# A change to a kernel

A Trainium2 kernel in raw Bass. Each change is traced through the code before it is run; then its result is given, and at the end why.

## The inputs

From the reference program:

~~~python
kernel_name = 'mk_gnn_resnorm_d2_gnn_r8_069c86'
~~~

The reference program's inputs, by name, type and shape:

~~~text
x: float32 [1250, 512]
src: int32 [21250]
dst: int32 [21250]
L0_gnn_W: float32 [512, 512]
L0_gnn_a: float32 [1024, 1]
L0_gnn_base_w: float32 [512, 512]
L0_gnn_spline_w: float32 [512, 512, 8]
L1_gnn_W1: float32 [512, 512]
L1_gnn_b1: float32 [512]
L1_gnn_W2: float32 [512, 512]
L1_gnn_b2: float32 [512]
L1_gnn_gamma: float32 [512]
L1_gnn_beta: float32 [512]
~~~

## The kernel

This version passes the check below. Parts that the changes do not touch are left out, as marked.

~~~python
import concourse.bass as bass
from concourse import mybir
from contextlib import ExitStack
F32 = mybir.dt.float32
R32 = mybir.dt.float32r
F16 = mybir.dt.float16
U16 = mybir.dt.uint16
I32 = mybir.dt.int32
ALU = mybir.AluOpType
ACT = mybir.ActivationFunctionType
AX = mybir.AxisListType
N = 1250
F = 512
P = 125
J = N // P
FT = F // 128
E = 21250
KC = E // P
CPB = KC // J
SLACK = 2
NB = 6
CH = 3
W = 418
NP = CH * W
EROWS = 85
EH = KC // EROWS
NS = 8
GRID_STEP = 2.0 / 5
GRID_0 = -3 * GRID_STEP - 1.0
SLOPE = 0.2
ABSENT = 1e30
EPS = 1e-5
HALF = J // 2
HW = HALF * P
STEPS = FT * (NS + 1)
IOTA = N + 2 * P
def at_least(eng, sem, value):
    if isinstance(value, int) and value <= 0:
        return
    eng.wait_ge(sem, value)
class CountingSemaphores:
    def __init__(self, sem, kind):
        self.onehot_ready = sem(kind + "_onehot_ready")
        self.chunks_summed = sem(kind + "_chunks_summed")
        self.block_taken = sem(kind + "_block_taken")
        self.turned = sem(kind + "_turned")
        self.turn_taken = sem(kind + "_turn_taken")
        self.masked = sem(kind + "_masked")
        self.max_ready = sem(kind + "_max_ready")
def pipeline(steps, *parts):
    for slot in range(-max(lead for lead, _ in parts), steps):
        for lead, part in parts:
            if 0 <= slot + lead < steps:
                part(slot + lead)
def gnn_kernel(nc, x, src, dst, W0, a0, base_w, spline_w, W1, b1, W2, b2, gamma, beta, out):
    ctx = ExitStack()
    with ctx:
        def keep(name, shape, dt):
            return ctx.enter_context(nc.sbuf_tensor(name, shape, dt))
        def region(name, size, *lives):
            made = []
            for life in lives:
                with ExitStack() as stack:
                    made += [stack.enter_context(nc.sbuf_tensor(*t)) for t in life]
            keep(name, [128, size // 4], F32)
            return made
        def sem(name):
            return ctx.enter_context(nc.semaphore(name))
        x_f = keep("x_f", [P, J, F], F32)
        crc = keep("crc", [P, J, NP], U16)
        ident = keep("ident", [128, 128], F32)
        ones = keep("ones", [128, 128], F32)
        ones_r = keep("ones_r", [128, 128], R32)
        ec = keep("ec", [P, 2, KC + 4], F32)
        st = keep("st", [P, 2, J], F32)
        wa = keep("wa", [128, 2, FT], F32)
# ... lines 77 to 85 left out
        stats = keep("stats", [P, J, 6], F32)
        mv = keep("mv", [P, J, 2], F32)
        rstd = keep("rstd", [P, J], F32)
        bstats = keep("bstats", [128, FT, CH, 6], F32)
        bmv = keep("bmv", [128, FT, 2], F32)
        bsc = keep("bsc", [128, FT, 2], F32)
        (oh_src, oh_dst, stage, iota, w_st,
         raw0, base0, raw1, base1, w1h, w1l, w2h, w2l) = region(
            "place_1", 36864,
            [("oh_src", [P, NB, NP], F16), ("oh_dst", [P, NB, 2 * P], F16), ("stage", [P, NP], F32),
             ("iota", [P, IOTA], F16), ("w_st", [128, FT, F], F32)],
            [("raw0", [128, FT, 1024], F32), ("base0", [128, FT, 128], F32),
             ("raw1", [128, FT, 1024], F32), ("base1", [128, FT, 128], F32)],
            [("w1h", [128, FT, F], R32), ("w1l", [128, FT, F], R32),
             ("w2h", [128, FT, F], R32), ("w2l", [128, FT, F], R32)])
        (dgn, ct, vb, ab, bb, sb_, w12, a1) = region(
            "place_2", 25088,
            [("dgn", [P, 2, J, P], F32)],
            [("ct", [P, J, NP], U16)],
            [("vb", [128, 2, HW], F32), ("ab", [128, 3, HW], F32), ("bb", [128, 2, HW], F32),
             ("sb_", [128, 3, HW], F32)],
            [("w12", [128, 2, FT, F], F32), ("a1", [128, FT, W], F32)])
        (pen, tm, t_b, wk, ph, pl, wh, wl, bh, bl, a1h, a1l, ch, ch2, cl) = region(
            "place_3", 20096,
# ... lines 110 to 115 left out
        (s_b, zm_b, m_b, u_b, cb, hh, hl) = region(
            "place_4", 15072,
            [("s_b", [P, NP], F32), ("zm_b", [P, NP], F32), ("m_b", [P, NP], F32)],
            [("u_b", [128, 2, HW], F32), ("cb", [128, 3, HW], F32)],
            [("hh", [128, FT, W], R32), ("hl", [128, FT, W], R32)])
        (xh, xl, raw2, base2, raw3, base3, x1h, x1l) = region(
            "place_5", 40960,
            [("xh", [P, J, F], R32), ("xl", [P, J, F], R32)],
            [("raw2", [128, FT, 1024], F32), ("base2", [128, FT, 128], F32),
             ("raw3", [128, FT, 1024], F32), ("base3", [128, FT, 128], F32)],
            [("x1h", [P, J, F], R32), ("x1l", [P, J, F], R32)])
        (e_i, e_f, a_row, dga, junk, lob, hib, viol, agg, zt) = region(
            "place_6", 20096,
            [("e_i", [EROWS, 2, EH * P], I32), ("e_f", [EROWS, 2, EH * P], F32),
             ("a_row", [1, 2 * F], F32), ("dga", [128, 2, FT, 128], F32), ("junk", [128, 2, F], F32),
             ("lob", [P, KC + 18], F32), ("hib", [P, KC + 18], F32), ("viol", [P, KC + 2], F32)],
            [("agg", [128, FT, NP], F32)],
            [("zt", [128, FT, NP], F32)])
        raws = [raw0, raw1, raw2, raw3]
        bases = [base0, base1, base2, base3]
        ps = ctx.enter_context(nc.psum_tensor("ps", [128, 8, 512], F32))
        edges_in = sem("edges_in"); x_in = sem("x_in"); w_in = sem("w_in"); a_in = sem("a_in")
        cols_in = sem("cols_in"); raw_in = [sem(f"raw{i}_in") for i in range(FT)]; w12_in = sem("w12_in")
        consts = sem("consts"); consts_v = sem("consts_v"); edges_f = sem("edges_f"); edges_t = sem("edges_t")
        edges_ready = sem("edges_ready")
        a_wide = sem("a_wide"); wa_ready = sem("wa_ready"); dga_ready = sem("dga_ready")
        wa_wide = sem("wa_wide"); st_ready = sem("st_ready"); dgn_ready = sem("dgn_ready")
        st_wide = sem("st_wide"); st_rows = sem("st_rows"); viol_step = sem("viol_step")
        viol_sum = sem("viol_sum"); flag_ready = sem("flag_ready")
        x_hi_ready = sem("x_hi_ready"); x_lo_ready = sem("x_lo_ready")
        fast, slow = CountingSemaphores(sem, "fast"), CountingSemaphores(sem, "slow")
        mx_ready = sem("mx_ready"); zm_step = sem("zm_step"); zm_wide = sem("zm_wide")
        zm_row = sem("zm_row"); m_row = sem("m_row"); diag_added = sem("diag_added")
        low = sem("low"); leaky = sem("leaky"); shifted = sem("shifted"); exped = sem("exped")
        p_ready = sem("p_ready"); p_hi = sem("p_hi"); p_lo = sem("p_lo"); p_used = sem("p_used")
        den_step = sem("den_step"); rden_ready = sem("rden_ready"); den_sum = sem("den_sum"); agg_ready = sem("agg_ready")
# ... lines 152 to 164 left out
        PSW = [(3 * par, 3 * par + 3) for par in range(2)]
        def wide(par):
            return ps[0:P, PSW[par][0]:PSW[par][1], 0:W]
        def rows(t):
            return t.rearrange("p (c w) -> p c w", w=W)
        ROUNDS = ((0, 4), (4, 8), (8, J))
        def turn_block(pe, sems, b, r0, apart=1):
            at_least(pe, sems.block_taken, b + 1)
            for r, (lo, hi) in enumerate(ROUNDS):
                bank = 6 + (r0 + r) % 2
                at_least(pe, sems.turn_taken, 3 * b + r - apart)
                for n, rt in enumerate(range(lo, hi)):
                    last = pe.transpose(ps[0:P, bank, n * P:(n + 1) * P], stage[:, rt * P:(rt + 1) * P],
                                        ident[0:P, 0:P])
                last.then_inc(sems.turned, 1)
        def take_block(act, sems, b, summed, par):
            at_least(act, sems.chunks_summed, summed)
            at_least(act, sems.turned, 3 * b)
            act.activation(rows(stage[:, :]), wide(par), ACT.Copy)
            act.activation(ct[:, bass.ds(b, 1), :].rearrange("p o (c w) -> p (o c) w", w=W), wide(par),
                           ACT.Copy).then_inc(sems.block_taken, 1)
        def take_turned(act, sems, b, r0):
            for r, (lo, hi) in enumerate(ROUNDS):
                bank = 6 + (r0 + r) % 2
                at_least(act, sems.turned, 3 * b + r + 1)
                bankv = ps[0:P, bank, 0:(hi - lo) * P].rearrange("p (n c) -> p n c", c=P)
                act.activation(crc[:, lo:hi, bass.ds(b * P, P)], bankv, ACT.Copy)
                if r == 0:
                    at_least(act, sems.masked, b)
                act.activation(pen[:, lo:hi, :], bankv, ACT.Relu, bias=absent[0:P, :],
                               scale=-ABSENT).then_inc(sems.turn_taken, 1)
        def mask_block(pool, sems, b):
            at_least(pool, sems.turn_taken, 3 * (b + 1))
            at_least(pool, sems.max_ready, b)
            trow = t_b[:, bass.ds(b * P, P)].rearrange("p (o c) -> p o c", o=1).broadcast_to([P, J, P])
            pool.tensor_tensor(tm[:, :, :], trow, pen[:, :, :], ALU.subtract).then_inc(sems.masked, 1)
        def max_block(dve, sems, b):
            at_least(dve, sems.masked, b + 1)
            dve.tensor_reduce(mxb[:, :, bass.ds(b, 1)], tm[:, :, :], AX.X, ALU.max).then_inc(sems.max_ready, 1)
        def chunk_free(b, m):
            if m >= NB:
                return CPB * b + m - NB + 3
            if isinstance(b, int) and b == 0:
                return (0, 0, 0, 0, 1, 2)[m]
            before = (12, 13, 14, 15, 16, 11)[m]
            return CPB * (b - 1) + before + 3
        def each_pair(eng, body):
            body(0, True, False)
            with eng.Fori(1, J // 2 - 1) as i:
                body(i, False, False)
            body(J // 2 - 1, False, True)
        FIRST_SLOT = 4
        SUMMED = KC + SLACK
        def widths(c):
            return min(W, N - c * W)
        def chunk(c):
            return slice(c * W, (c + 1) * W)
        def diagonal(dve, diag, col, p, tiles):
            eye = ident[0:p, 0:p].rearrange("p (o c) -> p o c", o=1).broadcast_to([p, tiles, p])
            val = col.rearrange("p (t o) -> p t o", o=1).broadcast_to([p, tiles, p])
            return dve.tensor_tensor(diag, eye, val, ALU.mult)
        def layer_stats(dve, ready, stat, var, h):
            for j in range(h * HALF, (h + 1) * HALF):
                dve.wait_ge(ready, j + 1)
                dve.bn_stats(stats[:, j, :], x_f[:, j, :]).then_inc(stat, 1)
            for j in range(h * HALF, (h + 1) * HALF):
                dve.wait_ge(stat, j + 1)
                dve.bn_aggr(mv[:, j, :], stats[:, j, :]).then_inc(var, 1)
        def layer_std(act, var, std, h):
            act.wait_ge(var, (h + 1) * HALF)
            act.activation(rstd[:, h * HALF:(h + 1) * HALF], mv[:, h * HALF:(h + 1) * HALF, 1], ACT.Sqrt,
                           bias=eps[0:P, :]).then_inc(std, 1)
        def layer_scale(dve, std, step, ready, h):
            half = slice(h * HALF, (h + 1) * HALF)
            dve.wait_ge(std, h + 1)
            dve.reciprocal(rstd[:, half], rstd[:, half]).then_inc(step, 1)
            dve.wait_ge(step, h + 1)
            for j in range(h * HALF, (h + 1) * HALF):
                dve.tensor_scalar(x_f[:, j, :], x_f[:, j, :], mv[:, j, 0:1], rstd[:, j:j + 1],
                                  ALU.subtract, ALU.mult).then_inc(ready, 1)
        def skip_first(part):
            return lambda q: part(q) if q else None
        def spline(q):
            return q - q // (NS + 1) - 1
        def is_silu(q):
            return q % (NS + 1) == 0
        def each_block(eng, body):
            body(0)
            with eng.Fori(1, J) as b:
                body(b)
        block = ctx.enter_context(nc.Block())
        @block.sync
        def _(sp):
            for i, v in enumerate((src, dst)):
                sp.dma_start(e_i[:, i, :], v.rearrange("(q w) -> q w", w=EH * P)).then_inc(edges_in, 16)
            sp.dma_start(a_row[:, :], a0.rearrange("n o -> o n")).then_inc(a_in, 16)
            sp.dma_start(w_st[:, :, :], W0.rearrange("(t p) o -> p t o", p=128)).then_inc(w_in, 16)
            sp.dma_start(x_f[:, :, :], x.rearrange("(j p) f -> p j f", p=P)).then_inc(x_in, 16)
            for i, v in enumerate((b1, b2, gamma, beta)):
                sp.dma_start(cols[:, i, :], v.rearrange("(t p) -> p t", p=128),
                             allow_slow_non_contiguous=True
                             ).then_inc(cols_in, 16)
            sw = spline_w.rearrange("(t p) i c -> p t (i c)", p=128)
            bw = base_w.rearrange("(t p) i -> p t i", p=128)
            def load_raw(it):
                sp.dma_start(raws[it][:, :, :], sw[:, :, it * 1024:(it + 1) * 1024]).then_inc(raw_in[it], 16)
                sp.dma_start(bases[it][:, :, :], bw[:, :, it * 128:(it + 1) * 128]).then_inc(raw_in[it], 16)
            sp.wait_ge(zm_row, 1)
            load_raw(0)
            load_raw(1)
            sp.wait_ge(p_used, CH * J)
            load_raw(2)
            load_raw(3)
            sp.wait_ge(basis_lo, 2 * STEPS)
            for i, v in enumerate((W1, W2)):
                sp.dma_start(w12[:, i, :, :], v.rearrange("(t p) o -> p t o", p=128)).then_inc(w12_in, 16)
            ov = out.rearrange("(j p) f -> p j f", p=P)
            for h in range(2):
                sp.wait_ge(out_ready, (h + 1) * HALF)
                sp.dma_start(ov[:, h * HALF:(h + 1) * HALF, :],
                             x_f[:, h * HALF:(h + 1) * HALF, :]).then_inc(stored, 16)
            sp.wait_ge(stored, 32)
        @block.gpsimd
        def _(pool):
            pool.memset(ident[:, :], 0.0).then_inc(consts, 1)
            pool.memset(ones[:, :], 1.0).then_inc(consts, 1)
            pool.wait_ge(consts, 2)
            pool.affine_select(out=ident[:, :], in_=ident[:, :], compare_op=ALU.not_equal, fill=1.0, base=0,
                               pattern=[[-1, 128]], channel_multiplier=1).then_inc(consts, 1)
            pool.iota(iota[:, :], [[1, IOTA]], base=0, channel_multiplier=0,
                      allow_small_or_imprecise_dtypes=True)
            pool.memset(ec[:, :, KC:], -1.0)
            pool.memset(crc[:, :, N:], 0)
            pool.memset(absent[:, :], ABSENT)
            pool.memset(eps[:, :], EPS)
            pool.memset(s_b[:, N:], 0.0)
            pool.memset(zm_b[:, N:], 0.0)
            pool.memset(lob[:, 0:SLACK], 0.0)
            pool.iota(lob[:, SLACK:SLACK + KC], [[P, J], [0, CPB]], base=0, channel_multiplier=0,
                      allow_small_or_imprecise_dtypes=True)
            pool.iota(hib[:, 0:(J + 1) * CPB], [[P, J + 1], [0, CPB]], base=P, channel_multiplier=0,
                      allow_small_or_imprecise_dtypes=True)
            for c in range(NS):
                last = pool.memset(knot[:, c:c + 1], -float(c + 2))
            last.then_inc(consts, 1)
            pool.wait_ge(x_hi_ready, 1)
            pool.tensor_tensor(xl[:, :, :], x_f[:, :, :], xh[:, :, :].bitcast(F32), ALU.subtract)\
                .then_inc(x_lo_ready, 1)
            pool.wait_ge(st_rows, 2)
            def pair(i, first, last):
                for par in range(2):
                    mask_block(pool, fast, 2 * i + par)
            each_pair(pool, pair)
            pool.wait_ge(flag_ready, 1)
            general = pool.value_load(flag[0:1, 0:1], min_val=0, max_val=1)
            with pool.If(general != 0):
                each_block(pool, lambda b: mask_block(pool, slow, b))
                pool.nop()
            def low_part(q):
                pool.wait_ge(p_hi, q + 1)
                at_least(pool, p_used, q - 1)
                pool.tensor_tensor(pl[:, q % 2, :], wk[:, q % 5, :], ph[:, q % 2, :].bitcast(F32),
                                   ALU.subtract).then_inc(p_lo, 1)
            pipeline(CH * J, (1, low_part))
            def basis_sum(q):
                if not is_silu(q):
                    pool.wait_ge(cubed, spline(q) + 1)
                    pool.tensor_tensor(sb_[:, q % 3, :], sb_[:, q % 3, :], bb[:, spline(q) % 2, :],
                                       ALU.add).then_inc(basis, 1)
            def basis_low(q):
                pool.wait_ge(basis_hi, q + 1)
                at_least(pool, step_used, q - 1)
                pool.tensor_tensor(bl[:, q % 2, :], sb_[:, q % 3, :], bh[:, q % 2, :].bitcast(F32),
                                   ALU.subtract).then_inc(basis_lo, 1)
            pipeline(2 * STEPS, (1, basis_low), (2, basis_sum))
            def hidden_low(c, t):
                pool.wait_ge(a1_hi, c * FT + t + 1)
                at_least(pool, m2_sum, c)
                pool.tensor_tensor(a1l[:, t, :], a1[:, t, :], a1h[:, t, :].bitcast(F32),
                                   ALU.subtract).then_inc(a1_lo, 1)
            for j in range(J):
                pool.wait_ge(x1_hi, j + 1)
                pool.tensor_tensor(x1l[:, j, :], x_f[:, j, :], x1h[:, j, :].bitcast(F32),
                                   ALU.subtract).then_inc(x1_lo, 1)
            for c in range(CH):
                for t in range(FT):
                    hidden_low(c, t)
        @block.scalar
        def _(act):
            act.wait_ge(consts, 4)
            act.activation(ones_r[:, :], ones[:, :], ACT.Copy).then_inc(consts_v, 1)
            act.wait_ge(x_in, 16)
            act.activation(xh[:, :, :], x_f[:, :, :], ACT.Copy).then_inc(x_hi_ready, 1)
            for i, row in enumerate((s_b, t_b)):
                act.wait_ge(st_wide, i + 1)
                for c in range(CH):
                    last = act.activation(row[:, c * W:c * W + widths(c)], ps[0:P, 3 * i + c, 0:widths(c)], ACT.Copy)
                last.then_inc(st_rows, 1)
            def pair(i, first, last):
                for par in range(2):
                    b = 2 * i + par
                    if not (first and par == 0):
                        take_turned(act, fast, b - 1, 1 - par)
                    take_block(act, fast, b, CPB * (b + 1) + SLACK, par)
            each_pair(act, pair)
            take_turned(act, fast, J - 1, 1)
            act.wait_ge(flag_ready, 1)
            general = act.value_load(flag[0:1, 0:1], min_val=0, max_val=1)
            with act.If(general != 0):
                def general_block(b):
                    take_block(act, slow, b, KC * (b + 1), 0)
                    take_turned(act, slow, b, 0)
# ... lines 377 to 382 left out
            def high_part(q):
                act.wait_ge(p_ready, q + 1)
                at_least(act, p_used, q - 1)
                act.activation(ph[:, q % 2, :], wk[:, q % 5, :], ACT.Copy).then_inc(p_hi, 1)
            def exponential(q):
                act.wait_ge(shifted, q + 1)
                act.activation(wk[:, q % 5, :], wk[:, q % 5, :], ACT.Exp).then_inc(exped, 1)
            pipeline(CH * J, (1, high_part), (3, exponential))
            def distance(q):
                if not is_silu(q):
                    n = spline(q)
                    act.wait_ge(u_ready, n // NS + 1)
                    at_least(act, clipped, n - 1)
                    act.activation(vb[:, n % 2, :], u_b[:, n // NS % 2, :], ACT.Abs,
                                   bias=knot[:, n % NS:n % NS + 1]).then_inc(dist, 1)
            def square(q):
                at_least(act, basis_lo, q - 2)
# ... lines 400 to 409 left out
            def weight_high(q):
                act.wait_ge(w_turned, q + 1)
                at_least(act, step_used, q - 1)
                act.activation(wh[:, q % 2, :], ps[:, 5 + q % 2, :], ACT.Copy).then_inc(w_hi, 1)
            def basis_high(q):
                if is_silu(q):
                    act.wait_ge(silu_ready, q // (NS + 1) + 1)
                else:
                    act.wait_ge(basis, spline(q) + 1)
                at_least(act, step_used, q - 1)
                act.activation(bh[:, q % 2, :], sb_[:, q % 3, :], ACT.Copy).then_inc(basis_hi, 1)
            Q = 2 * STEPS
# ... lines 422 to 432 left out
            def count_high(q):
                at_least(act, c_used, q - 1)
                act.activation(ch[:, q % 2, :], crc[:, q % J, chunk(q // J)], ACT.Copy).then_inc(c_hi, 1)
            def h_high(c):
                for t in range(FT):
                    act.wait_ge(c_used, (c + 1) * J)
                    at_least(act, m1_sum, c * FT)
                    act.activation(hh[:, t, :], ps[:, t, 0:W], ACT.Copy).then_inc(h_hi, 1)
            def hidden(c, t):
                act.wait_ge(m1_sum, c * FT + t + 1)
                at_least(act, a1_lo, (c - 1) * FT + t + 1)
                at_least(act, m2_sum, c * FT)
                act.activation(a1[:, t, :], ps[:, 4 + t, 0:W], ACT.Relu, bias=cols[:, 0, t:t + 1]).then_inc(a1_ready, 1)
            def hidden_high(c, t):
                act.wait_ge(a1_ready, c * FT + t + 1)
                act.activation(a1h[:, t, :], a1[:, t, :], ACT.Copy).then_inc(a1_hi, 1)
            def take_z(c):
                for t in range(FT):
                    act.wait_ge(m2_sum, c * FT + t + 1)
                    act.activation(zt[:, t, chunk(c)], ps[:, 4 + t, 0:W], ACT.Identity,
                                   bias=cols[:, 1, t:t + 1]).then_inc(z_ready, 1)
            def wide_counts_high(c):
                with act.If(general != 0):
                    for j in range(J):
                        at_least(act, wide_used, c * J + j)
                        act.activation(ch2[:, :], crc[:, j, chunk(c)], ACT.Copy).then_inc(wide_hi, 1)
                    act.nop()
# ... lines 460 to 497 left out
        def _(dve):
            dve.wait_ge(edges_in, 32)
            dve.tensor_copy(e_f[:, :, :], e_i[:, :, :]).then_inc(edges_f, 1)
            dve.wait_ge(edges_t, 1)
            dve.wait_ge(consts, 4)
            for i in range(2):
                last = dve.tensor_copy(ec[:, i, 0:KC].rearrange("p (q h) -> p h q", h=EH),
                                       ps[0:P, 7, i * KC:(i + 1) * KC].rearrange("p (h q) -> p h q", h=EH))
            last.then_inc(edges_ready, 1)
            dve.wait_ge(edges_ready, 1)
            dve.tensor_tensor(viol[:, 0:KC], ec[:, 1, 0:KC], lob[:, 0:KC], ALU.is_lt).then_inc(viol_step, 1)
            dve.wait_ge(viol_step, 1)
            dve.tensor_tensor(lob[:, 0:KC], ec[:, 1, 0:KC], hib[:, SLACK:SLACK + KC], ALU.is_ge).then_inc(viol_step, 1)
            dve.wait_ge(viol_step, 2)
            dve.tensor_tensor(viol[:, 0:KC], viol[:, 0:KC], lob[:, 0:KC], ALU.add).then_inc(viol_step, 1)
            dve.wait_ge(viol_step, 3)
            dve.tensor_reduce(viol[:, KC:KC + 1], viol[:, 0:KC], AX.X, ALU.max).then_inc(viol_step, 1)
            dve.wait_ge(w_in, 16)
            dve.wait_ge(a_wide, 1)
            for i in range(2):
                for k in range(FT):
                    n = i * FT + k
                    at_least(dve, wa_ready, n - 1)
                    dve.tensor_tensor_reduce(out=junk[:, n % 2, :], in0=w_st[:, k, :], in1=ps[:, i, :],
                                             scale=1.0, scalar=0.0, op0=ALU.mult, op1=ALU.add,
                                             accum_out=wa[:, i, k:k + 1]).then_inc(wa_ready, 1)
            dve.wait_ge(wa_ready, 2 * FT)
            for i in range(2):
                diagonal(dve, dga[:, i, :, :], wa[:, i, :], 128, FT).then_inc(dga_ready, 1)
            dve.wait_ge(viol_sum, 1)
            dve.tensor_scalar(flag[:, :], ps[0:1, 7, 500:501], 1.0, None, ALU.min).then_inc(flag_ready, 1)
            dve.wait_ge(wa_wide, 1)
            dve.wait_ge(x_in, 16)
            for i in range(2):
                for j in range(J):
                    n = i * J + j
                    at_least(dve, st_ready, n - 1)
                    dve.tensor_tensor_reduce(out=junk[0:P, n % 2, :], in0=x_f[:, j, :], in1=ps[0:P, 2 + i, :],
                                             scale=1.0, scalar=0.0, op0=ALU.mult, op1=ALU.add,
                                             accum_out=st[:, i, j:j + 1]).then_inc(st_ready, 1)
            dve.wait_ge(st_ready, 2 * J)
            for i in range(2):
                diagonal(dve, dgn[:, i, :, :], st[:, i, :], P, J).then_inc(dgn_ready, 1)
            def onehot(sems, k, slot, window, width):
                dve.tensor_scalar(oh_src[:, slot, :], iota[:, 0:NP], ec[:, 0, bass.ds(k, 1)], None, ALU.is_equal)
                dve.tensor_scalar(oh_dst[:, slot, 0:width], iota[:, bass.ds(window * P, width)],
                                  ec[:, 1, bass.ds(k, 1)], None, ALU.is_equal).then_inc(sems.onehot_ready, 1)
            for k in range(SLACK):
                onehot(fast, k, FIRST_SLOT + k, 0, P)
            def pair(i, first, last):
                for par in range(2):
                    b = 2 * i + par
                    for m in range(CPB):
                        at_least(dve, fast.chunks_summed, chunk_free(b, m))
                        onehot(fast, CPB * b + m + SLACK, m % NB, b, P if m < CPB - 2 * SLACK else 2 * P)
                        if m == 3 and not first:
                            max_block(dve, fast, b - 2)
            each_pair(dve, pair)
            max_block(dve, fast, J - 2)
            max_block(dve, fast, J - 1)
            general = dve.value_load(flag[0:1, 0:1], min_val=0, max_val=1)
            with dve.If(general != 0):
                dve.wait_ge(fast.chunks_summed, SUMMED)
                def general_block(b):
                    at_least(dve, slow.chunks_summed, KC * b)
                    onehot(slow, 0, 0, b, P)
                    with dve.Fori(1, KC) as k:
                        dve.wait_ge(slow.chunks_summed, KC * b + k)
                        onehot(slow, k, 0, b, P)
                    max_block(dve, slow, b)
                each_block(dve, general_block)
                dve.wait_ge(slow.max_ready, J)
                dve.wait_ge(slow.turn_taken, 3 * J)
                dve.nop()
            dve.wait_ge(fast.max_ready, J)
            dve.wait_ge(fast.turn_taken, 3 * J)
            dve.tensor_reduce(mx[:, :], mxb[:, :, :], AX.X, ALU.max).then_inc(zm_step, 1)
            dve.wait_ge(zm_step, 1)
            dve.tensor_tensor(mx[:, :], mx[:, :], st[:, 0, :], ALU.add).then_inc(zm_step, 1)
            dve.wait_ge(zm_step, 2)
            diagonal(dve, tm[:, :, :], mx[:, :], P, J).then_inc(zm_step, 1)
            for rt in range(J):
                last = dve.tensor_tensor(crc[:, rt, rt * P:(rt + 1) * P], crc[:, rt, rt * P:(rt + 1) * P],
                                         ident[0:P, 0:P], ALU.add)
            last.then_inc(diag_added, 1)
            dve.wait_ge(zm_row, 1)
            dve.scalar_tensor_tensor(m_b[:, :], zm_b[:, :], SLOPE, zm_b[:, :], ALU.mult, ALU.max).then_inc(m_row, 1)
            def lower(q):
                at_least(dve, p_lo, q - 4)
                dve.scalar_tensor_tensor(wk[:, q % 5, :], s_b[:, chunk(q // J)], st[:, 1, q % J:q % J + 1],
                                         zm_b[:, chunk(q // J)], ALU.add, ALU.min).then_inc(low, 1)
            def leak(q):
                dve.wait_ge(low, q + 1)
                dve.scalar_tensor_tensor(wk[:, q % 5, :], wk[:, q % 5, :], SLOPE, wk[:, q % 5, :],
                                         ALU.mult, ALU.max).then_inc(leaky, 1)
            def shift(q):
                dve.wait_ge(leaky, q + 1)
                dve.tensor_tensor(wk[:, q % 5, :], wk[:, q % 5, :], m_b[:, chunk(q // J)],
                                  ALU.subtract).then_inc(shifted, 1)
            def weigh(q):
                dve.wait_ge(exped, q + 1)
                dve.tensor_tensor(wk[:, q % 5, :], wk[:, q % 5, :], ct[:, q % J, chunk(q // J)],
                                  ALU.mult).then_inc(p_ready, 1)
            def position(n):
                at_least(dve, dist, NS * (n - 1))
                g, it = n // FT, n % FT
                dve.tensor_scalar(u_b[:, n % 2, :], agg[:, it, g * HW:(g + 1) * HW], 1.0 / GRID_STEP,
                                  -GRID_0 / GRID_STEP, ALU.mult, ALU.add).then_inc(u_ready, 1)
# ... lines 606 to 621 left out
            def clip(q):
                if not is_silu(q):
                    n = spline(q)
                    dve.wait_ge(dist, n + 1)
                    at_least(dve, cubed, n - 2)
                    dve.tensor_scalar(ab[:, n % 3, :], vb[:, n % 2, :], 2.0, 0.0, ALU.subtract, ALU.min)
                    dve.tensor_scalar(cb[:, n % 3, :], vb[:, n % 2, :], 1.0, 0.0, ALU.subtract, ALU.min)\
                       .then_inc(clipped, 1)
# ... lines 630 to 637 left out
            def weight_low(q):
                dve.wait_ge(w_hi, q + 1)
                dve.tensor_tensor(wl[:, q % 2, :], ps[:, 5 + q % 2, :], wh[:, q % 2, :].bitcast(F32),
                                  ALU.subtract).then_inc(w_lo, 1)
            def add_x(g):
                dve.wait_ge(step_used, (g + 1) * STEPS)
                for n in range(HALF):
                    j = g * HALF + n
                    dve.tensor_tensor(x_f[:, j, :], ps[0:P, n, :], x_f[:, j, :], ALU.add).then_inc(added, 1)
            Q = 2 * STEPS
            weight_low(0)
            def first_half(q):
                if q == STEPS - 1:
                    add_x(0)
                if q == STEPS + 5:
                    layer_stats(dve, added, ln_stat, ln_var, 0)
                if q == STEPS + 12:
                    layer_scale(dve, ln_std, ln_rstd, x1_ready, 0)
# ... lines 656 to 664 left out
            def batch_stats(c):
                for t in range(FT):
                    dve.wait_ge(z_ready, c * FT + t + 1)
                    dve.bn_stats(bstats[:, t, c, :], zt[:, t, c * W:c * W + widths(c)]).then_inc(bn_stat, 1)
# ... lines 669 to 698 left out
            for h in range(2):
                for n in range(HALF):
                    j = h * HALF + n
                    dve.wait_ge(z_turned, j + 1)
                    dve.scalar_tensor_tensor(x_f[:, j, :], x_f[:, j, :], 2.0, ps[0:P, j % 4, :], ALU.mult,
                                             ALU.add).then_inc(out_added, 1)
                layer_stats(dve, out_added, out_stat, out_var, h)
                layer_scale(dve, out_std, out_rstd, out_ready, h)
        @block.tensor
        def _(pe):
            pe.wait_ge(consts, 4)
            pe.wait_ge(edges_f, 1)
            for i in range(2):
                for h in range(EH):
# ... lines 713 to 720 left out
            pe.wait_ge(viol_step, 4)
            pe.wait_ge(edges_ready, 1)
            pe.matmul(ps[0:1, 7, 500:501], viol[:, KC:KC + 1], ones[0:P, 0:1], start=True, stop=True)\
              .then_inc(viol_sum, 1)
            for i in range(2):
                pe.wait_ge(dga_ready, i + 1)
                last = pe.matmul(ps[0:P, 2 + i, :], ones[:, 0:P], dga[:, i, :, :].rearrange("p t c -> p (t c)"),
                                 start=True, stop=True)
            last.then_inc(wa_wide, 1)
            def spread(diag, bank):
                for c in range(CH):
                    last = pe.matmul(ps[0:P, bank + c, 0:widths(c)], ones[0:P, 0:P],
                                     diag[:, c * W:c * W + widths(c)], start=True, stop=True)
                return last
            for i in range(2):
                pe.wait_ge(dgn_ready, i + 1)
                spread(dgn[:, i, :, :].rearrange("p j c -> p (j c)"), 3 * i).then_inc(st_wide, 1)
            def count(slot, off, par, start, stop):
                for c in range(CH):
                    last = pe.matmul(ps[0:P, 3 * par + c, 0:W], oh_dst[:, slot, off:off + P],
                                     oh_src[:, slot, chunk(c)], start=start, stop=stop)
                return last
            pe.wait_ge(st_rows, 2)
            for k in range(SLACK):
                pe.wait_ge(fast.onehot_ready, k + 1)
                count(FIRST_SLOT + k, 0, 0, k == 0, False).then_inc(fast.chunks_summed, 1)
            def pair(i, first, last):
                for par in range(2):
                    b = 2 * i + par
                    for m in range(CPB):
                        pe.wait_ge(fast.onehot_ready, CPB * b + m + SLACK + 1)
                        op = count(m % NB, 0, par, False, m == CPB - 1)
                        if m >= CPB - 2 * SLACK and not (last and par == 1):
                            if m == CPB - 2 * SLACK:
                                at_least(pe, fast.block_taken, b)
                            op = count(m % NB, P, 1 - par, m == CPB - 2 * SLACK, False)
                        op.then_inc(fast.chunks_summed, 1)
                        if m == 5 and not (first and par == 0):
                            turn_block(pe, fast, b - 1, 1 - par)
            each_pair(pe, pair)
            turn_block(pe, fast, J - 1, 1)
            pe.wait_ge(flag_ready, 1)
            general = pe.value_load(flag[0:1, 0:1], min_val=0, max_val=1)
            with pe.If(general != 0):
                pe.wait_ge(fast.block_taken, J)
                pe.wait_ge(fast.turn_taken, 3 * J)
                def general_block(b):
                    at_least(pe, slow.block_taken, b)
                    pe.wait_ge(slow.onehot_ready, KC * b + 1)
                    count(0, 0, 0, True, False).then_inc(slow.chunks_summed, 1)
                    with pe.Fori(1, KC - 1) as k:
                        pe.wait_ge(slow.onehot_ready, KC * b + k + 1)
                        count(0, 0, 0, False, False).then_inc(slow.chunks_summed, 1)
                    pe.wait_ge(slow.onehot_ready, KC * (b + 1))
                    count(0, 0, 0, False, True).then_inc(slow.chunks_summed, 1)
                    turn_block(pe, slow, b, 0, 0)
                each_block(pe, general_block)
                pe.nop()
            pe.wait_ge(zm_step, 3)
            spread(tm[:, :, :].rearrange("p j c -> p (j c)"), 0).then_inc(zm_wide, 1)
            pe.wait_ge(x_lo_ready, 1)
            pe.wait_ge(consts_v, 1)
            pe.wait_ge(zm_row, 1)
            for q in range(CH * J):
                c, j = q // J, q % J
                pe.wait_ge(p_lo, q + 1)
                start, stop = j == 0, j == J - 1
# ... lines 788 to 812 left out
            Q = 2 * STEPS
# ... lines 814 to 867 left out
            def hidden_layer(c):
                layer(c, w1h, w1l, hh, hl, h_lo,
                      lambda t: at_least(pe, z_ready, (c - 1) * FT + t + 1), m1_sum)
            def output_layer(c):
                layer(c, w2h, w2l, a1h, a1l, a1_lo,
                      lambda t: at_least(pe, a1_ready, c * FT + t + 1), m2_sum)
# ... lines 874 to 889 left out
_INS = ["x", "src", "dst", "L0_gnn_W", "L0_gnn_a", "L0_gnn_base_w", "L0_gnn_spline_w", "L1_gnn_W1", "L1_gnn_b1",
        "L1_gnn_W2", "L1_gnn_b2", "L1_gnn_gamma", "L1_gnn_beta"]
def kernel(**inputs):
# ... lines 893 to 898 left out
    for name in _INS:
        a = _np.ascontiguousarray(inputs[name])
        arrays[f"in_{name}"] = a
        args.append(nc.dram_tensor(f"in_{name}", a.shape, _mybir.dt.from_np(a.dtype), kind="ExternalInput").ap())
    args.append(nc.dram_tensor("out_0", (N, F), _mybir.dt.float32, kind="ExternalOutput").ap())
# ... lines 904 to 907 left out
~~~

## The check

Each version is built for the chip and then run in the instruction-level simulator with its race detector on. The run must end, and the outputs must be finite and agree with the reference within bounds. A version can fail by a data race, a semaphore race, a deadlock, NaN or inf, wrong values, a read of memory that it has not written, or a refusal by the build. The simulator fills memory that was never written with NaN and refuses most reads of bytes that still belong to an earlier tile.

## Change 1, to the kernel above

~~~diff
--- before.py
+++ after.py
@@ -67,7 +67,6 @@
         def sem(name):
             return ctx.enter_context(nc.semaphore(name))
         x_f = keep("x_f", [P, J, F], F32)
-        crc = keep("crc", [P, J, NP], U16)
         ident = keep("ident", [128, 128], F32)
         ones = keep("ones", [128, 128], F32)
         ones_r = keep("ones_r", [128, 128], R32)
@@ -89,18 +88,22 @@
         bstats = keep("bstats", [128, FT, CH, 6], F32)
         bmv = keep("bmv", [128, FT, 2], F32)
         bsc = keep("bsc", [128, FT, 2], F32)
-        (oh_src, oh_dst, stage, iota, w_st,
+        (e_i, e_f, a_row, dga, crc) = region(
+            "place_0", 25088,
+            [("e_i", [EROWS, 2, EH * P], I32), ("e_f", [EROWS, 2, EH * P], F32),
+             ("a_row", [1, 2 * F], F32), ("dga", [128, 2, FT, 128], F32)],
+            [("crc", [P, J, NP], U16)])
+        (oh_src, oh_dst, stage, iota, w_st, off,
          raw0, base0, raw1, base1, w1h, w1l, w2h, w2l) = region(
             "place_1", 36864,
             [("oh_src", [P, NB, NP], F16), ("oh_dst", [P, NB, 2 * P], F16), ("stage", [P, NP], F32),
-             ("iota", [P, IOTA], F16), ("w_st", [128, FT, F], F32)],
+             ("iota", [P, IOTA], F16), ("w_st", [128, FT, F], F32), ("off", [P, NP], F16)],
             [("raw0", [128, FT, 1024], F32), ("base0", [128, FT, 128], F32),
              ("raw1", [128, FT, 1024], F32), ("base1", [128, FT, 128], F32)],
             [("w1h", [128, FT, F], R32), ("w1l", [128, FT, F], R32),
              ("w2h", [128, FT, F], R32), ("w2l", [128, FT, F], R32)])
-        (dgn, ct, vb, ab, bb, sb_, w12, a1) = region(
+        (ct, vb, ab, bb, sb_, w12, a1) = region(
             "place_2", 25088,
-            [("dgn", [P, 2, J, P], F32)],
             [("ct", [P, J, NP], U16)],
             [("vb", [128, 2, HW], F32), ("ab", [128, 3, HW], F32), ("bb", [128, 2, HW], F32),
              ("sb_", [128, 3, HW], F32)],
@@ -124,10 +127,9 @@
             [("raw2", [128, FT, 1024], F32), ("base2", [128, FT, 128], F32),
              ("raw3", [128, FT, 1024], F32), ("base3", [128, FT, 128], F32)],
             [("x1h", [P, J, F], R32), ("x1l", [P, J, F], R32)])
-        (e_i, e_f, a_row, dga, junk, lob, hib, viol, agg, zt) = region(
+        (junk, wab, dgn, lob, hib, viol, agg, zt) = region(
             "place_6", 20096,
-            [("e_i", [EROWS, 2, EH * P], I32), ("e_f", [EROWS, 2, EH * P], F32),
-             ("a_row", [1, 2 * F], F32), ("dga", [128, 2, FT, 128], F32), ("junk", [128, 2, F], F32),
+            [("junk", [128, 2, F], F32), ("wab", [P, 2, F], F32), ("dgn", [P, J, P], F32),
              ("lob", [P, KC + 18], F32), ("hib", [P, KC + 18], F32), ("viol", [P, KC + 2], F32)],
             [("agg", [128, FT, NP], F32)],
             [("zt", [128, FT, NP], F32)])
@@ -140,9 +142,10 @@
         edges_ready = sem("edges_ready")
         a_wide = sem("a_wide"); wa_ready = sem("wa_ready"); dga_ready = sem("dga_ready")
         wa_wide = sem("wa_wide"); st_ready = sem("st_ready"); dgn_ready = sem("dgn_ready")
+        row_taken = sem("row_taken"); wab_ready = sem("wab_ready"); product = sem("product"); onehot_act = sem("onehot_act"); off_ready = sem("off_ready")
         st_wide = sem("st_wide"); st_rows = sem("st_rows"); viol_step = sem("viol_step")
         viol_sum = sem("viol_sum"); flag_ready = sem("flag_ready")
-        x_hi_ready = sem("x_hi_ready"); x_lo_ready = sem("x_lo_ready")
+        crc_padded = sem("crc_padded"); x_hi_ready = sem("x_hi_ready"); x_lo_ready = sem("x_lo_ready")
         fast, slow = CountingSemaphores(sem, "fast"), CountingSemaphores(sem, "slow")
         mx_ready = sem("mx_ready"); zm_step = sem("zm_step"); zm_wide = sem("zm_wide")
         zm_row = sem("zm_row"); m_row = sem("m_row"); diag_added = sem("diag_added")
@@ -184,6 +187,8 @@
             act.activation(ct[:, bass.ds(b, 1), :].rearrange("p o (c w) -> p (o c) w", w=W), wide(par),
                            ACT.Copy).then_inc(sems.block_taken, 1)
         def take_turned(act, sems, b, r0):
+            if isinstance(b, int) and b == 0:
+                act.wait_ge(crc_padded, 1)
             for r, (lo, hi) in enumerate(ROUNDS):
                 bank = 6 + (r0 + r) % 2
                 at_least(act, sems.turned, 3 * b + r + 1)
@@ -196,8 +201,10 @@
         def mask_block(pool, sems, b):
             at_least(pool, sems.turn_taken, 3 * (b + 1))
             at_least(pool, sems.max_ready, b)
+            mask_block_on(pool, b).then_inc(sems.masked, 1)
+        def mask_block_on(eng, b):
             trow = t_b[:, bass.ds(b * P, P)].rearrange("p (o c) -> p o c", o=1).broadcast_to([P, J, P])
-            pool.tensor_tensor(tm[:, :, :], trow, pen[:, :, :], ALU.subtract).then_inc(sems.masked, 1)
+            return eng.tensor_tensor(tm[:, :, :], trow, pen[:, :, :], ALU.subtract)
         def max_block(dve, sems, b):
             at_least(dve, sems.masked, b + 1)
             dve.tensor_reduce(mxb[:, :, bass.ds(b, 1)], tm[:, :, :], AX.X, ALU.max).then_inc(sems.max_ready, 1)
@@ -213,6 +220,7 @@
             with eng.Fori(1, J // 2 - 1) as i:
                 body(i, False, False)
             body(J // 2 - 1, False, True)
+        SHARED = (7, 15)
         FIRST_SLOT = 4
         SUMMED = KC + SLACK
         def widths(c):
@@ -294,7 +302,6 @@
             pool.iota(iota[:, :], [[1, IOTA]], base=0, channel_multiplier=0,
                       allow_small_or_imprecise_dtypes=True)
             pool.memset(ec[:, :, KC:], -1.0)
-            pool.memset(crc[:, :, N:], 0)
             pool.memset(absent[:, :], ABSENT)
             pool.memset(eps[:, :], EPS)
             pool.memset(s_b[:, N:], 0.0)
@@ -307,13 +314,29 @@
             for c in range(NS):
                 last = pool.memset(knot[:, c:c + 1], -float(c + 2))
             last.then_inc(consts, 1)
-            pool.wait_ge(x_hi_ready, 1)
-            pool.tensor_tensor(xl[:, :, :], x_f[:, :, :], xh[:, :, :].bitcast(F32), ALU.subtract)\
-                .then_inc(x_lo_ready, 1)
-            pool.wait_ge(st_rows, 2)
+            def products(n0, n1):
+                for n in range(n0, n1):
+                    i, j = (1, n) if n < J else (0, n - J)
+                    at_least(pool, st_ready, n - 1)
+                    pool.tensor_tensor(junk[0:P, n % 2, :], x_f[:, j, :], wab[:, i, :], ALU.mult)\
+                        .then_inc(product, 1)
+            pool.wait_ge(x_in, 16)
+            pool.wait_ge(wab_ready, 1)
+            products(0, J)
+            pool.wait_ge(edges_f, 1)
+            pool.wait_ge(wa_wide, 1)
+            pool.memset(crc[:, :, N:], 0).then_inc(crc_padded, 1)
+            pool.wait_ge(st_rows, 1)
             def pair(i, first, last):
                 for par in range(2):
-                    mask_block(pool, fast, 2 * i + par)
+                    b = 2 * i + par
+                    if not (last and par == 1):
+                        mask_block(pool, fast, b)
+                    if first:
+                        products(J + par * HALF, J + (par + 1) * HALF)
+                    pool.wait_ge(x_hi_ready, b + 1)
+                    pool.tensor_tensor(xl[:, bass.ds(b, 1), :], x_f[:, bass.ds(b, 1), :],
+                                       xh[:, bass.ds(b, 1), :].bitcast(F32), ALU.subtract).then_inc(x_lo_ready, 1)
             each_pair(pool, pair)
             pool.wait_ge(flag_ready, 1)
             general = pool.value_load(flag[0:1, 0:1], min_val=0, max_val=1)
@@ -353,19 +376,48 @@
         def _(act):
             act.wait_ge(consts, 4)
             act.activation(ones_r[:, :], ones[:, :], ACT.Copy).then_inc(consts_v, 1)
-            act.wait_ge(x_in, 16)
-            act.activation(xh[:, :, :], x_f[:, :, :], ACT.Copy).then_inc(x_hi_ready, 1)
-            for i, row in enumerate((s_b, t_b)):
-                act.wait_ge(st_wide, i + 1)
-                for c in range(CH):
-                    last = act.activation(row[:, c * W:c * W + widths(c)], ps[0:P, 3 * i + c, 0:widths(c)], ACT.Copy)
-                last.then_inc(st_rows, 1)
+            act.wait_ge(wa_wide, 1)
+            act.activation(wab[:, :, :], ps[0:P, 2:4, :], ACT.Copy).then_inc(wab_ready, 1)
+            def sums(n0, n1):
+                for n in range(n0, n1):
+                    i, j = (1, n) if n < J else (0, n - J)
+                    act.wait_ge(product, n + 1)
+                    act.activation(junk[0:P, n % 2, :], junk[0:P, n % 2, :], ACT.Copy,
+                                   accum_out=st[:, i, j:j + 1]).then_inc(st_ready, 1)
+            def take_row(i, row):
+                for r, (lo, hi) in enumerate(ROUNDS):
+                    act.wait_ge(st_wide, 3 * i + r + 1)
+                    act.activation(row[:, lo * P:hi * P], ps[0:P, 6 + r % 2, 0:(hi - lo) * P], ACT.Copy)\
+                       .then_inc(row_taken, 1)
+                act.nop().then_inc(st_rows, 1)
+            def onehot_src(b, m):
+                k = CPB * b + m + SLACK
+                act.wait_ge(fast.chunks_summed, chunk_free(b, m))
+                act.activation(off[:, :], iota[:, 0:NP], ACT.Abs, bias=ec[:, 0, bass.ds(k, 1)], scale=-1.0)\
+                   .then_inc(off_ready, 1)
+                act.wait_ge(off_ready, 2 * (b - 2) + (m == SHARED[1]) + 1)
+                act.activation(oh_src[:, m % NB, :], off[:, :], ACT.Relu, bias=ones[0:P, 0:1], scale=-1.0)\
+                   .then_inc(onehot_act, 1)
+            sums(0, J)
             def pair(i, first, last):
                 for par in range(2):
                     b = 2 * i + par
+                    if first and par == 1:
+                        take_row(0, t_b)
+                    if not first:
+                        onehot_src(b, SHARED[0])
                     if not (first and par == 0):
                         take_turned(act, fast, b - 1, 1 - par)
+                    if not first:
+                        onehot_src(b, SHARED[1])
+                    if last and par == 0:
+                        take_row(1, s_b)
+                    act.wait_ge(x_in, 16)
+                    act.activation(xh[:, bass.ds(b, 1), :], x_f[:, bass.ds(b, 1), :], ACT.Copy)\
+                       .then_inc(x_hi_ready, 1)
                     take_block(act, fast, b, CPB * (b + 1) + SLACK, par)
+                    if first:
+                        sums(J + par * HALF, J + (par + 1) * HALF)
             each_pair(act, pair)
             take_turned(act, fast, J - 1, 1)
             act.wait_ge(flag_ready, 1)
@@ -526,20 +578,10 @@
                 diagonal(dve, dga[:, i, :, :], wa[:, i, :], 128, FT).then_inc(dga_ready, 1)
             dve.wait_ge(viol_sum, 1)
             dve.tensor_scalar(flag[:, :], ps[0:1, 7, 500:501], 1.0, None, ALU.min).then_inc(flag_ready, 1)
-            dve.wait_ge(wa_wide, 1)
-            dve.wait_ge(x_in, 16)
-            for i in range(2):
-                for j in range(J):
-                    n = i * J + j
-                    at_least(dve, st_ready, n - 1)
-                    dve.tensor_tensor_reduce(out=junk[0:P, n % 2, :], in0=x_f[:, j, :], in1=ps[0:P, 2 + i, :],
-                                             scale=1.0, scalar=0.0, op0=ALU.mult, op1=ALU.add,
-                                             accum_out=st[:, i, j:j + 1]).then_inc(st_ready, 1)
-            dve.wait_ge(st_ready, 2 * J)
-            for i in range(2):
-                diagonal(dve, dgn[:, i, :, :], st[:, i, :], P, J).then_inc(dgn_ready, 1)
-            def onehot(sems, k, slot, window, width):
-                dve.tensor_scalar(oh_src[:, slot, :], iota[:, 0:NP], ec[:, 0, bass.ds(k, 1)], None, ALU.is_equal)
+            def onehot(sems, k, slot, window, width, shared=False):
+                if not shared:
+                    dve.tensor_scalar(oh_src[:, slot, :], iota[:, 0:NP], ec[:, 0, bass.ds(k, 1)], None,
+                                      ALU.is_equal)
                 dve.tensor_scalar(oh_dst[:, slot, 0:width], iota[:, bass.ds(window * P, width)],
                                   ec[:, 1, bass.ds(k, 1)], None, ALU.is_equal).then_inc(sems.onehot_ready, 1)
             for k in range(SLACK):
@@ -549,11 +591,22 @@
                     b = 2 * i + par
                     for m in range(CPB):
                         at_least(dve, fast.chunks_summed, chunk_free(b, m))
-                        onehot(fast, CPB * b + m + SLACK, m % NB, b, P if m < CPB - 2 * SLACK else 2 * P)
+                        onehot(fast, CPB * b + m + SLACK, m % NB, b, P if m < CPB - 2 * SLACK else 2 * P,
+                               not first and m in SHARED)
+                        if first and par == 1 and m == 6:
+                            dve.wait_ge(st_ready, J)
+                            diagonal(dve, dgn[:, :, :], st[:, 1, :], P, J).then_inc(dgn_ready, 1)
+                        if last and par == 0 and m == 6:
+                            dve.wait_ge(st_ready, 2 * J)
+                            dve.wait_ge(st_wide, len(ROUNDS))
+                            diagonal(dve, dgn[:, :, :], st[:, 0, :], P, J).then_inc(dgn_ready, 1)
                         if m == 3 and not first:
                             max_block(dve, fast, b - 2)
             each_pair(dve, pair)
             max_block(dve, fast, J - 2)
+            dve.wait_ge(fast.turn_taken, 3 * J)
+            dve.wait_ge(fast.max_ready, J - 1)
+            mask_block_on(dve, J - 1).then_inc(fast.masked, 1)
             max_block(dve, fast, J - 1)
             general = dve.value_load(flag[0:1, 0:1], min_val=0, max_val=1)
             with dve.If(general != 0):
@@ -732,15 +785,22 @@
                     last = pe.matmul(ps[0:P, bank + c, 0:widths(c)], ones[0:P, 0:P],
                                      diag[:, c * W:c * W + widths(c)], start=True, stop=True)
                 return last
-            for i in range(2):
+            def spread_row(i):
                 pe.wait_ge(dgn_ready, i + 1)
-                spread(dgn[:, i, :, :].rearrange("p j c -> p (j c)"), 3 * i).then_inc(st_wide, 1)
+                for r, (lo, hi) in enumerate(ROUNDS):
+                    if i:
+                        pe.wait_ge(fast.turn_taken, 3 * (J - 2))
+                    at_least(pe, row_taken, 3 * i + r - 1)
+                    pe.matmul(ps[0:P, 6 + r % 2, 0:(hi - lo) * P], ones[0:P, 0:P],
+                              dgn[:, lo:hi, :].rearrange("p j c -> p (j c)"), start=True, stop=True)\
+                      .then_inc(st_wide, 1)
             def count(slot, off, par, start, stop):
                 for c in range(CH):
                     last = pe.matmul(ps[0:P, 3 * par + c, 0:W], oh_dst[:, slot, off:off + P],
                                      oh_src[:, slot, chunk(c)], start=start, stop=stop)
                 return last
-            pe.wait_ge(st_rows, 2)
+            pe.wait_ge(edges_ready, 1)
+            pe.wait_ge(wab_ready, 1)
             for k in range(SLACK):
                 pe.wait_ge(fast.onehot_ready, k + 1)
                 count(FIRST_SLOT + k, 0, 0, k == 0, False).then_inc(fast.chunks_summed, 1)
@@ -749,14 +809,23 @@
                     b = 2 * i + par
                     for m in range(CPB):
                         pe.wait_ge(fast.onehot_ready, CPB * b + m + SLACK + 1)
+                        if not first and m in SHARED:
+                            pe.wait_ge(onehot_act, 2 * (b - 2) + (m == SHARED[1]) + 1)
                         op = count(m % NB, 0, par, False, m == CPB - 1)
                         if m >= CPB - 2 * SLACK and not (last and par == 1):
                             if m == CPB - 2 * SLACK:
                                 at_least(pe, fast.block_taken, b)
                             op = count(m % NB, P, 1 - par, m == CPB - 2 * SLACK, False)
                         op.then_inc(fast.chunks_summed, 1)
-                        if m == 5 and not (first and par == 0):
+                        if first and par == 1 and m == 7:
+                            spread_row(0)
+                            pe.wait_ge(row_taken, 3)
+                            pe.wait_ge(flag_ready, 1)
+                        if m == (8 if first else 5) and not (first and par == 0):
                             turn_block(pe, fast, b - 1, 1 - par)
+                        if last and par == 0 and m == 9:
+                            spread_row(1)
+                            pe.wait_ge(row_taken, 6)
             each_pair(pe, pair)
             turn_block(pe, fast, J - 1, 1)
             pe.wait_ge(flag_ready, 1)
@@ -778,7 +847,7 @@
                 pe.nop()
             pe.wait_ge(zm_step, 3)
             spread(tm[:, :, :].rearrange("p j c -> p (j c)"), 0).then_inc(zm_wide, 1)
-            pe.wait_ge(x_lo_ready, 1)
+            pe.wait_ge(x_lo_ready, J)
             pe.wait_ge(consts_v, 1)
             pe.wait_ge(zm_row, 1)
             for q in range(CH * J):
~~~

### Trace

1. The diff, in order.
   - `crc` leaves its own `keep` and becomes the second life of a new region `place_0`, whose first life is `e_i`, `e_f`, `a_row`, `dga`.
   - `place_1` gains `off` (fp16 `[P, NP]`). `dgn` leaves `place_2`. `place_6` drops four tensors, gains `wab` and a one-row `dgn`.
   - New semaphores: `row_taken`, `wab_ready`, `product`, `onehot_act`, `off_ready`, `crc_padded`.
   - `take_turned` waits on `crc_padded` for block 0. `mask_block` is split. `SHARED = (7, 15)`.
   - GpSimd: `products` into `junk`; `crc` padding moved; wait on `st_rows` drops from 2 to 1; products 10 to 19 and the `xl` pieces sit in the pair loop.
   - ScalarE: takes `wab` from banks 2 and 3; `sums`, `take_row`, `onehot_src`; `xh` by block.
   - VectorE: the `tensor_tensor_reduce` loop over `x_f` goes; `diagonal` into `dgn` moves into the pair loop; the last mask moves here.
   - TensorE: `spread_row` on banks 6 and 7; initial wait is now `edges_ready` and `wab_ready`; waits on `onehot_act`; `x_lo_ready` now reaches `J`.

2. Space. P is 125, J is 10, NP is 1254, EH is 2. `place_0`: the first life is 2000 + 2000 + 4096 + 4096 = 12192 bytes and `crc` is 10·1254·2 = 25080, under 25088. `place_1`: 15048 + 3000 + 5016 + 3000 + 8192 + 2508 = 36764. With each tensor rounded to 32 bytes it is 15072 + 3008 + 5024 + 3008 + 8192 + 2528 = 36832, under 36864. `place_6`: 4096 + 4096 + 5024 + 768 + 768 + 704 = 15456, under 20096. The new region replaces a tensor of nearly its size, so total growth is a few bytes.

3. Does the `crc` padding overwrite live bytes? `pool.memset(crc[:, :, N:], 0)` lands, for row 0, at bytes 2500 to 2508, which is inside `e_f`; later rows land in `a_row` and `dga`. It waits on `edges_f` and `wa_wide`. `wa_wide` is on the matmul that reads `dga`; that matmul waits on `dga_ready`, and VectorE reaches that only after `dve.wait_ge(edges_t, 1)` and `dve.wait_ge(a_wide, 1)`. The readers of all four tensors are done. ScalarE writes `crc` only after `act.wait_ge(crc_padded, 1)`, so this closes.

4. PSUM banks without `st_rows` 2 on TensorE. The first `count` writes banks 0 to 2. Banks 0 and 1 were read by VectorE for `wa`, before `dga_ready`, before `wa_wide`, before `wab_ready`; banks 2 and 3 are read by `act.activation(wab[:, :, :], ps[0:P, 2:4, :], ACT.Copy)`, whose increment is `wab_ready`. Bank 7's edge data is covered by `edges_ready`. `pe.wait_ge(wab_ready, 1)` stands before the loop, so the order holds.

5. `junk` as a two-slot buffer between GpSimd and ScalarE. Product n waits for `st_ready` ≥ n−1, which is sum n−2, the last reader of slot n % 2. Sum n waits for `product` ≥ n+1. For n = 0 to 9: `products(0, J)` on GpSimd and `sums(0, J)` on ScalarE meet each other with nothing in between. VectorE's earlier use of `junk` precedes `wa_wide`. After this `product` is 10 and `st_ready` is 10. Row index: `(1, n)` fills `st[:, 1, :]`, from which the first `dgn` is made, and `take_row(0, t_b)` receives it, which matches the old pairing.

6. ScalarE's first trip, i = 0, `first` true. With par = 0, b = 0: `if first and par == 1` is skipped, `onehot_src` is skipped, `take_turned` is skipped. Then `xh` row 0, with `x_in` already due. Then `take_block(act, fast, 0, 19, 0)`, waiting for `chunks_summed` ≥ 17 + 2 = 19. Then, still in par = 0:
   `if first:` / `sums(J + par * HALF, J + (par + 1) * HALF)`
   that is `sums(10, 15)`. Its first line is `act.wait_ge(product, n + 1)` with n = 10, so `product` ≥ 11.

7. Can `chunks_summed` reach 19? VectorE makes chunk one-hots for b = 0 without ScalarE's help, since `not first and m in SHARED` is false, and TensorE counts them. Values 1 and 2 come from the SLACK chunks, 3 to 19 from m = 0 to 16. TensorE's only extra wait in b = 0 is `at_least(pe, fast.block_taken, 0)`, which returns at once. So `take_block(0)` completes and ScalarE does arrive at the wait for `product` ≥ 11.

8. Who raises `product` to 11? The only increment printed is inside GpSimd's `products`. After `products(0, J)` GpSimd runs, in order: `pool.wait_ge(edges_f, 1)`, `pool.wait_ge(wa_wide, 1)`, the padding memset, then `pool.wait_ge(st_rows, 1)`. Only after this comes the pair loop; in its par = 0 the call `mask_block(pool, fast, 0)` precedes `products(10, 15)`. So product 11 needs both `st_rows` ≥ 1 and `fast.turn_taken` ≥ 3.

9. Who raises `st_rows`? Only `act.nop().then_inc(st_rows, 1)` at the end of `take_row`. The first such call is `if first and par == 1: take_row(0, t_b)`, in ScalarE's par = 1, after par = 0 has ended, hence after `sums(10, 15)`. `fast.turn_taken` is raised by `take_turned(act, fast, 0, 0)`, also in par = 1.
   Could ScalarE pass its own wait? A wait stands in that engine's own instruction stream, and the Trainium skill says the ScalarE queue is strict FIFO. Nothing behind the wait for `product` ≥ 11 executes.
   The cycle: ScalarE waits for `product` ≥ 11 from GpSimd; GpSimd waits for `st_rows` ≥ 1 from ScalarE, issued after that wait. No third engine touches either semaphore. This does not depend on data or on timing.

10. What stops behind it. VectorE in b = 1 passes m = 6, since `st_ready` is already 10, and makes `dgn`. TensorE runs `spread_row(0)`: rounds 0 and 1 need `row_taken` ≥ −1 and ≥ 0, and return at once; round 2 needs `row_taken` ≥ 1, which ScalarE never gives. All the compute engines then wait for ever. The DMA queue waits on `zm_row`.

11. Remaining places, briefly. The `st_rows` increment sits on a nop; the Trainium skill warns that a trailing nop does not signal completion of an engine instruction. GpSimd's read of `t_b` also waits for `turn_taken` ≥ 3, carried by later activations in the same FIFO, so no unordered read of `t_b` follows. `off` as a tensor name is shadowed inside `count` by its parameter, which that function alone means to use. `off_ready` counts 2·(b−2) + 1 and + 2 match two calls per block from b = 2, and `onehot_act` the same. VectorE's last mask waits for `turn_taken` 30 and `max_ready` 9. No failure found there, and none of these is reached.

12. Weighing. Nothing met earlier than the stall, in the opening products, the padding or the first block, shows a race, an unwritten read or an illegal operand. The cycle of steps 6 to 9 is certain on every schedule. The left-out lines hold other functions and declarations; an increment of the new `product` there is not to be expected. The forecast is that the run will stop in the first pair, with ScalarE and GpSimd waiting on each other.

Verdict before the run: it deadlocks (chance of passing: 3 in 100).

### Result

The version deadlocked.

~~~text
DeadlockException: Deadlock detected!
simulate(): machine quiescent with 27 timeline(s) still parked — deadlock:
  core 0 I-128: parked on SemWait { wait: SyncWait { sync_type: semaphore, id: 127, ant_name: Some("st_rows"), wait_mode: sem_ge_imm, wait_value: Some(1), wait_reg: None }, receive_overhead_ns: 8 }
  core 0 I-2696: parked on SemWait { wait: SyncWait { sync_type: semaphore, id: 135, ant_name: Some("fast_chunks_summed"), wait_mode: sem_ge_imm, wait_value: Some(28), wait_reg: None }, receive_overhead_ns: 7 }
  core 0 I-4800: parked on SemWait { wait: SyncWait { sync_type: semaphore, id: 121, ant_name: Some("row_taken"), wait_mode: sem_ge_imm, wait_value: Some(1), wait_reg: None }, receive_overhead_ns: 29 }
  core 0 I-62: parked on SemWait { wait: SyncWait { sync_type: semaphore, id: 151, ant_name: Some("zm_row"), wait_mode: sem_ge_imm, wait_value: Some(1), wait_reg: None }, receive_overhead_ns: 0 }
[cut]
~~~

## Trying a fix

Steps 6 to 9 found it: I-128 is GpSimd's `st_rows` ≥ 1, I-4800 TensorE's `row_taken` ≥ 1. The cut message omits `product`. `mask_block(pool, fast, 1)` before `products(15, 20)` hides a second cycle through `turn_taken` ≥ 6. Both product halves must precede these waits; ScalarE's order can stay.

~~~diff
--- before.py
+++ after.py
@@ -327,12 +327,13 @@
             pool.wait_ge(wa_wide, 1)
             pool.memset(crc[:, :, N:], 0).then_inc(crc_padded, 1)
-            pool.wait_ge(st_rows, 1)
             def pair(i, first, last):
                 for par in range(2):
                     b = 2 * i + par
+                    if first:
+                        products(J + par * HALF, J + (par + 1) * HALF)
+                    if first and par == 0:
+                        pool.wait_ge(st_rows, 1)
                     if not (last and par == 1):
                         mask_block(pool, fast, b)
-                    if first:
-                        products(J + par * HALF, J + (par + 1) * HALF)
                     pool.wait_ge(x_hi_ready, b + 1)
                     pool.tensor_tensor(xl[:, bass.ds(b, 1), :], x_f[:, bass.ds(b, 1), :],
~~~

Products 10 to 14 now need only sums that follow `take_block` 0, and products 15 to 19 only sums that follow `take_block` 1. ScalarE then reaches `take_row` and block 2's `take_turned`. All counts and tile sizes stay. The `junk` handshake is unchanged, and later waits recount without a cycle. The remaining risk is a race that the stall hid, for instance around the `st_rows` nop, though `turn_taken` also guards `t_b`. Chance of passing: 83 in 100.

The patched version passed the check.

The pass confirms that the patch cures the fault, with no semaphore dropped. It was not run on a chip. It gives up having a mask start before its half of the products. In the forecast, "only sums that follow" is false: products 10 and 11 need sums 8 and 9, products 15 and 16 need sums 13 and 14. The cause's "must" holds only if ScalarE's order stays. The first half alone was not run.

## Why change 1 failed

The deciding rule comes from the code: each engine's stream meets its waits in order. Before the change one VectorE instruction multiplied and summed, and ScalarE took both rows ahead of the pair loop, so no product waited behind a mask. A chip would hang too (not run); the Trainium skill's page on hangs names unsatisfiable semaphore waits as a cause.

The trace in hindsight. The forecast was right, by the true cause: steps 6 to 9 decided it. Step 10's stall of TensorE and of the DMA queue matches the message. The trace stopped at the first cycle and did not name the one behind it, in block 1.

Step 3 is false in "later rows land in `a_row` and `dga`": row 4's padding starts at 4·2508 + 2500 = 12532, past the 12192 bytes of the first life, so only rows 1 to 3 do. Step 11 is false in "none of these is reached": `count`, whose parameter shadows `off`, runs in blocks 0 and 1 before the stall. Step 3's claim that all readers of the four tensors are done leans partly on left-out transposes and matmuls.

Step 12 assumed that no left-out line raises `product`; the parked `st_rows` wait agrees. The runs settle nothing about the nop that step 11 raised on a chip, and the patched version keeps it.

To carry over. When a two-engine exchange is split and interleaved into loops that also wait on each other, write out both engines' streams for the first trip, and on into the next as far as the waits of the first reach, and check that each half's producer stands before any wait that its consumer satisfies later.
